# A change to a kernel

A Trainium2 kernel in raw Bass. Each change is traced through the code before it is run; then its result is given, and at the end why.

## The inputs

From the reference program:

~~~python
kernel_name = 'mk_gnn_preln_d1_gnn_r8_57709c'
_drawn_inputs = setup_inputs
def setup_inputs(seed: int=0):
    np.random.seed(seed)
    _w = jnp.asarray
    def _rec_inputs():
        import jax
        import jax.numpy as jnp
        _gk = jax.random.key(seed)
        x = -0.0003713 + 1 * jax.random.normal(jax.random.fold_in(_gk, 1), (12500, 128), jnp.float32)
        src = jax.random.randint(jax.random.fold_in(_gk, 2), (200000,), 0, 12500, jnp.int32)
        dst = jax.random.randint(jax.random.fold_in(_gk, 3), (200000,), 0, 12500, jnp.int32)
        _o = jnp.argsort(dst, stable=True)
        src = src[_o]
        dst = dst[_o]
        return (x, src, dst)
    x, src, dst = _rec_inputs()
    def _L0_gnn_setup():
        import jax, jax.numpy as jnp
        import numpy as np
        N, E, D, H = (12500, 75000, 128, 512)
        key = jax.random.key(seed)
        ks = jax.random.split(key, 9)
        s = 0.05
        return {'z': jax.random.normal(ks[0], (N, D), dtype=jnp.float32), 'edge_index': jax.random.randint(ks[1], (2, E), 0, N, dtype=jnp.int64), 'Wg': jax.random.normal(ks[2], (D, D), dtype=jnp.float32) * s, 'Ws': jax.random.normal(ks[3], (D, D), dtype=jnp.float32) * s, 'bg': jnp.zeros((D,), dtype=jnp.float32), 'W1': jax.random.normal(ks[4], (D, H), dtype=jnp.float32) * s, 'b1': jnp.zeros((H,), dtype=jnp.float32), 'W2': jax.random.normal(ks[5], (H, H), dtype=jnp.float32) * s, 'b2': jnp.zeros((H,), dtype=jnp.float32), 'W3': jax.random.normal(ks[6], (H, D), dtype=jnp.float32) * s, 'b3': jnp.zeros((D,), dtype=jnp.float32)}
    _L0_gnn_all = _L0_gnn_setup()
    _L0_gnn_in = {k: v for k, v in _L0_gnn_all.items() if k in ('Wg', 'Ws', 'bg', 'W1', 'b1', 'W2', 'b2', 'W3', 'b3')}
    del _L0_gnn_all
    return {'x': x, 'src': src, 'dst': dst, 'L0_gnn_Wg': _L0_gnn_in['Wg'], 'L0_gnn_Ws': _L0_gnn_in['Ws'], 'L0_gnn_bg': _L0_gnn_in['bg'], 'L0_gnn_W1': _L0_gnn_in['W1'], 'L0_gnn_b1': _L0_gnn_in['b1'], 'L0_gnn_W2': _L0_gnn_in['W2'], 'L0_gnn_b2': _L0_gnn_in['b2'], 'L0_gnn_W3': _L0_gnn_in['W3'], 'L0_gnn_b3': _L0_gnn_in['b3']}
def setup_inputs(seed=0):
    import zlib
    import numpy as np
    out = dict(_drawn_inputs(seed))
    spreads = {'L0_gnn_bg': (0.0, 0.1),
     'L0_gnn_b1': (0.0, 0.1),
     'L0_gnn_b2': (0.0, 0.1),
     'L0_gnn_b3': (0.0, 0.1)}
    factors = {}
    for name, (base, spread) in spreads.items():
        noise = np.random.default_rng([zlib.crc32(name.encode()), seed]).standard_normal(out[name].shape)
        drawn = base * np.exp(spread * noise) if base else spread * noise
        out[name] = jnp.asarray(drawn.astype(out[name].dtype))
    for name, factor in factors.items():
        out[name] = (out[name] * factor).astype(out[name].dtype)
    return out
~~~

## The kernel

This version passes the check below. Parts that the changes do not touch are left out, as marked.

~~~python
from contextlib import ExitStack
import numpy as np
import concourse.bass as bass
from concourse import mybir
ALU = mybir.AluOpType
ACT = mybir.ActivationFunctionType
AX = mybir.AxisListType
F32 = mybir.dt.float32
F16 = mybir.dt.float16
I32 = mybir.dt.int32
P = 128
TP = 127
ROWS = 22
ROWS_OF = 98
# ... lines 15 to 22 stand in the diff
RW = 258
LOT = 1
OPEN_LOTS = 48
LOT_NS = 1000
BLK = 256
SUB = 128
# ... lines 29 to 35 stand in the diff
CT = TH // UCH
CQ = TH // 4
COUNTED = [*range(CQ), *range(2 * CQ, TH // 2)]
HALF = P // 2
PIECE = 6
WIDEST = 7
# ... lines 42 to 52 stand in the diff
EPS = 1e-5
def at(eng, sem, value):
    if not isinstance(value, int) or value > 0:
        eng.wait_ge(sem, value)
def wait_alone(eng, sem, value, passed):
    eng.wait_ge(sem, value)
    eng.sem_inc(passed)
def gnn_program(nc, x, src, dst, Wg, Ws, bg, W1, b1, W2, b2, W3, b3, out):
    N, D = x.shape
    E = src.shape[0]
    H = W1.shape[1]
    HC = H // P
    NT = BLK // P
    TILES = -(-E // P)
    BLOCKS = -(-N // BLK)
    SUBS = BLOCKS * NT
    UNITS = BLOCKS - PB
# ... lines 70 to 83 left out
    MEAN_BUFS = 4
    HI = ROWS_OF // 2
    HG = HI + HI % 2
    PAIRS = -(-HI // 2)
    NP = 2 * WSLOTS
# ... lines 89 to 108 stand in the diff
        ORDER += PERIODS[n][1]
        if n in EXTRA_BEHIND:
            EXTRA[n] = ((2 * pool + 2, 2 * pool + 3), pool)
            ORDER.append(pool)
            pool += 1
    LAST_UNIT, LAST_POOL = len(ORDER), len(ORDER) + 1
    ORDER += [BLOCKS - 1, PB - 1]
    PLACE = {m: k for k, m in enumerate(ORDER)}
    assert sorted(ORDER) == list(range(BLOCKS))
    with ExitStack() as ctx:
        def sb(name, shape, dt):
            return ctx.enter_context(nc.sbuf_tensor(name, shape, dt))
        def sem(name):
            return ctx.enter_context(nc.semaphore(name))
# ... lines 123 to 185 left out
        arena = sb("arena", [P, ARENA], F16)
        A_LB = HI * RW
        A_COUNT = A_LB + UT * HG
        A_EARLIER = A_COUNT + UT // 2 * HG
        A_PAY = A_EARLIER + NT * TH * TH
        A_OHR = A_PAY + 2 * UT * HI
        A_W = A_OHR + 2 * NT * CT * HALF
        unit_msgs = arena[:, 0:A_LB].rearrange("p (g w) -> p g w", w=RW)
# ... lines 194 to 197 left out
        counted = arena[:, A_COUNT:A_EARLIER].rearrange("p (h x) -> p h x", h=NT)
        group_count = arena[:, A_COUNT:A_EARLIER].rearrange("p (h t g) -> p h t g", h=NT, g=HG)
        earlier = arena[:, A_EARLIER:A_PAY].rearrange("p (h d t) -> p h d t", h=NT, t=TH)
        earlier_by_sum = arena[:, A_EARLIER:A_PAY].rearrange("p (h s x) -> p h s x", h=NT, s=2)
        oh_pay = arena[:, A_PAY:A_OHR].rearrange("p (t k g) -> p t k g", k=2, g=HI)
        group_rows = group16[:].rearrange("p (h k t) -> p h k t", h=NT, k=2)
        group_of = group_rows[:, :, 1]
        group_before = bass.AP(tensor=group_of.tensor, offset=0, ap=[group_of.ap[0], [2 * TH, NT], [1, TH], [1, TH]])
        oh_rank = arena[:, A_OHR:A_W].rearrange("p (b h t w) -> p b h t w", b=2, h=NT, t=CT)
        wide = arena[:, A_W:A_W + WSLOTS * WIDEST * BLK].rearrange("p (s g d) -> p s g d", s=WSLOTS, d=BLK)
        wide_l = arena[:, A_W:A_W + WSLOTS * WIDEST * BLK].rearrange("p (s g j w) -> p s g j w", s=WSLOTS, g=WIDEST, j=2)
        assert A_EARLIER <= A_W - HI * P and A_PAY <= A_W - HI * P + PIECE * P and A_OHR <= A_W - HI * P + 6 * PIECE * P
# ... lines 210 to 219 stand in the diff
        onehot = sb("onehot", [P, 2, W, P], F16)
        mask = onehot[:].rearrange("p b j w -> p (b j w)")[:, 0:TILES]
        own_pair = sb("own_pair", [P, 3, 2, BLK], F16)
        hown_odd = sb("hown_odd", [P, BLK], F32)
        xblk = sb("xblk", [P, 3, NT, D], F32)
        SLOTS = 3
        h2T = dense[:, 0:HC * BLK].rearrange("p (c n) -> p c n", c=HC)
        h3T = dense[:, HC * BLK:2 * HC * BLK].rearrange("p (c n) -> p c n", c=HC)
        hownT, meanT, h1T = (dense[:, (2 * HC + k) * BLK:(2 * HC + k + 1) * BLK] for k in range(3))
        count = arena[:, 0:2 * BLK].bitcast(F32)
        share = arena[:, 2 * BLK:4 * BLK].bitcast(F32)
        gen_tblk = arena[:, 4 * BLK:4 * BLK + NT * 2 * D].rearrange("p (t d) -> p t d", t=NT)
# ... lines 232 to 295 left out
        base_made = sem("base_made")
        split_done = sem("split_done")
        codes_split = sem("codes_split")
# ... lines 299 to 308 left out
        q_done = sem("q_done")
# ... lines 310 to 313 left out
        codes_out = sem("codes_out")
        codes_in = sem("codes_in")
# ... lines 316 to 391 left out
        def table_whole(eng):
            for s in range(2):
                eng.wait_ge(table_in[s], 16 * sum(len(chunk_parts(c)) for c in range(s, TC, 2)))
# ... lines 395 to 418 left out
        def behind(n):
            return EXTRA[n][1] if n in EXTRA else PERIODS[n + 1][1][0]
# ... lines 421 to 426 left out
        block = ctx.enter_context(nc.Block())
        @block.sync
        def _(sp):
            for c in range(TC):
                first, end = CHUNKS[c]
                for lo, hi, rows_of_x in x_parts(c):
                    sp.dma_start(xin[lo:hi, first:end], rows_of_x).then_inc(x_in[c], 16)
# ... lines 434 to 448 left out
            for c in range(TC):
                sp.wait_ge(pair_ready, c + 1)
                for lo, hi, first, end in chunk_parts(c):
                    sp.dma_start(chunk_of(t_rows, t_last, lo, hi, first, end), tab[lo:hi, first:end]).then_inc(table_in[c % 2], 16)
                if c == 0:
                    sp.dma_start(table[N:BLOCKS * BLK, :], tab[0:BLOCKS * BLK - N, 0]).then_inc(pad_in, 16)
# ... lines 455 to 462 left out
            def held(buf, t, n):
# ... lines 464 to 468 left out
            def load_table(m):
                for t, n, inc in parts_of(m):
                    sp.dma_start(held(gen_tblk, t, n), rows(table, m, t, n)).then_inc(gen_tblk_in, inc)
            def load_x(m, slot, xsem):
                for t, n, inc in parts_of(m):
                    sp.dma_start(held(xblk[:, slot], t, n), rows(x, m, t, n)).then_inc(xsem, inc)
            def store_block(m, k):
                sp.wait_ge(oblk_ready, k + 1)
                for t, n, inc in parts_of(m):
                    sp.dma_start(rows(out, m, t, n), held(oblk, t, n)).then_inc(out_in, inc)
# ... lines 479 to 501 left out
            def finish_block(k):
                slot, _use = slot_use(k)
                store_and_load(ORDER[k], k, slot, ORDER[k + SLOTS] if k + SLOTS < BLOCKS else None)
            for k in range(SLOTS):
# ... lines 506 to 511 stand in the diff
                for m in blocks:
                    finish_block(PLACE[m])
                if n in EXTRA:
                    finish_block(PLACE[EXTRA[n][1]])
            finish_block(LAST_UNIT)
            finish_block(LAST_POOL)
# ... lines 518 to 522 left out
        @block.gpsimd
        def _(pool):
# ... lines 525 to 542 left out
            for c in range(TC):
                s = c % 2
                _first, _rows, held = chunk_rows(c)
# ... lines 546 to 578 left out
        def _(pe):
# ... lines 580 to 604 left out
            def begin_sums(s):
                assert lots["given"] + OPEN_LOTS >= STEP_LOTS * s + (2 * GT + GT) // LOT
                at(pe, mean_done, s)
                for g in range(2 * s + 1 if s else 0, 2 * s + 3):
                    pe.wait_ge(gathered[g % RG], 16 * GT * (g // RG + 1))
                pe.wait_ge(onehot_ready, s + 1)
                if s == 0:
                    return None
                return pe.value_load(lead_row[0:1, s:s + 1], min_val=0, max_val=REACH)
            def sum_tiles(s, lead, tiles):
                for j in tiles:
                    mm = nc.tensor.matmul(main_ps[:, 0:2 * D + 1], onehot[:, s % 2, j, :],
                                          ring_column(window_slot(s, lead, j)), start=(j == 0), stop=(j == W - 1))
                    if s:
                        lots["summed"] = STEP_LOTS * (s - 1) + min(j + 1, 2 * GT) // LOT
                    pace(mm, 114, j == W - 1)
                    if j == W - 1:
                        mm.then_inc(seg_done, 1)
            def segment(s):
                sum_tiles(s, begin_sums(s), range(W))
# ... lines 625 to 636 left out
            def turn(k):
                turn_rows(k, *mean_of(ORDER[k]))
# ... lines 639 to 645 left out
            def place_chunk(n, c):
                if c == 0:
                    at(pe, pair_taken, PAIRS * n)
                pe.wait_ge(oh_rank_ready, UCH * n + c + 1)
                for t in range(CT):
                    for h in range(NT):
                        mm = nc.tensor.matmul(q_ps[h * HALF:(h + 1) * HALF], oh_rank[:, c % 2, h, t],
                                              oh_pay[:, h * TH + c * CT + t].rearrange("p k g -> p (k g)"),
                                              start=(c == 0 and t == 0), stop=(c == UCH - 1 and t == CT - 1))
                        pace(mm, 45, t == CT - 1)
                mm.then_inc(q_done, 1)
            def turn_codes(n):
                pe.wait_ge(q_ready, n + 1)
                nc.tensor.transpose(qT_ps, q_sb[:], ident[:]).then_inc(qT_done, 1)
            def gather_pairs(n, pairs):
                for pr in pairs:
# ... lines 662 to 664 left out
                    for g in range(2 * pr, min(2 * pr + 2, HI)):
                        for p, (lo, hi) in enumerate(PIECES):
                            if g == lo:
                                pe.wait_ge(wide_ready, 2 * NP * n + p + 1)
                            if lo <= g < hi:
                                piece, k = p, g - lo
                        if g % 2 == 0 and g >= 4:
                            pe.wait_ge(pair_taken, PAIRS * n + g // 2 - 1)
                        to = unit_ps[pr % 2][:, g % 2 * 2 * D:(g % 2 + 1) * 2 * D]
                        for j in range(2):
                            mm = nc.tensor.matmul(to, wide_l[:, piece % WSLOTS, k, j, :], tab[:, row_of(g, j), :],
                                                  start=(j == 0), stop=(j == 1))
                            pace(mm, 117, (g % 2 == 1 or g == HI - 1) and j == 1)
                    mm.then_inc(pair_done, 1)
            def sum_unit(n, pieces, last=False):
                for p in pieces:
# ... lines 681 to 687 stand in the diff
                        for h in range(NT):
                            mm = nc.tensor.matmul(unit_ps[h][:, 0:2 * D + 1],
                                                  wide[h * HALF:(h + 1) * HALF, (NP + p) % WSLOTS, g - lo, 0:P],
                                                  unit_msgs[h * HALF:(h + 1) * HALF, g, 0:2 * D + 1],
                                                  start=(g == 0), stop=(g == HI - 1))
                            pace(mm, 58, g == hi - 1)
                    mm.then_inc(sum_done, 1)
            def layer1(m, k, again=False):
                w = width(m)
                if not again:
                    pe.wait_ge(own_added, k + 1)
                pe.wait_ge(pre_ready, k + 1)
                nc.tensor.matmul(l1_ps[:, 0:w], ws[:], hown[0 if again else k % 2][:, 0:w], start=True, stop=False)
                if again:
                    pe.wait_ge(gen_mean_ready, k - BLOCKS + 1)
                nc.tensor.matmul(l1_ps[:, 0:w], wg[:], meanT[:, 0:w], start=False, stop=True).then_inc(l1_done, 1)
            def layer2(m, k, beside=None, paced=True):
# ... lines 705 to 715 left out
            def layer3(m, k, beside=None, paced=True):
                w = width(m)
                for c in range(HC):
                    for q in range(HC):
                        if c == 0 and q % 2 == 0:
                            pe.wait_ge(h2_ready, HC * k + q + 2)
                        if c >= 2 and q == 0:
                            pe.wait_ge(h3_ready, HC * k + c - 1)
# ... lines 724 to 731 left out
            def layer4(k, carried=0, beside=None, paced=True):
                at(pe, oblk_ready, k)
                at(pe, carry_taken, carried)
                for t in range(NT):
                    for q in range(HC):
                        if t == 0 and q in (0, HC - 1):
                            pe.wait_ge(h3_ready, HC * k + (HC if q else HC - 1))
# ... lines 739 to 746 left out
            def general_sums(m):
                wait_alone(pe, gen_counting, m + 1, pe_passed)
                def sum_tile(t, n):
                    first = isinstance(t, int) and t == 0
                    last = isinstance(t, int) and t == TILES - 1
# ... lines 752 to 754 left out
                    for half in range(2):
                        nc.tensor.matmul(gen_sum_ps, ring_tiles[:, 0, half * D:(half + 1) * D], to_nodes,
                                         start=(first and half == 0), stop=(last and half == 1))
                    nc.tensor.matmul(gen_count_ps, ones16[:], to_nodes, start=first, stop=last
                                     ).then_inc(gen_seg, 1)
                over_all_tiles(pe, m, sum_tile)
            def dense_block(m, k):
                pe.wait_ge(pre_ready, k)
                pe.wait_ge(gen_tblk_in, 16 * NT * (k - BLOCKS + 1))
                turn_own().then_inc(pre_turned, 1)
                layer1(m, k, True)
                layer2(m, k, paced=False)
                layer3(m, k, paced=False)
# ... lines 768 to 781 stand in the diff
                following = PERIODS[n + 1][1][0]
                leads = {}
                def beside_layer3(slot):
                    sum_tiles(steps[0], leads[0], range(min(AHEAD + 2 * slot, W), min(AHEAD + 2 * slot + 2, W)))
                    if slot == 8:
                        leads[1] = begin_sums(steps[1])
                    if slot >= 8:
                        sum_tiles(steps[1], leads[1], range(min(3 * (slot - 8), W), min(3 * (slot - 7), W)))
                    if slot == HC * HC - 1:
                        turn(PLACE[following])
                leads[0] = begin_sums(steps[0])
                sum_tiles(steps[0], leads[0], range(AHEAD))
                layer2(block, k)
                layer3(block, k, beside_layer3)
# ... lines 796 to 823 stand in the diff
                lead = begin_sums(steps[0])
                sum_tiles(steps[0], lead, range(AHEAD))
                layer2(first, k)
                gather_pairs(n, range(2))
                def beside_first(slot):
                    if AHEAD + slot < W:
                        sum_tiles(steps[0], lead, [AHEAD + slot])
                    if slot == CARRY_SLOT:
                        carry_groups(n + 1)
                    if slot == TURN_SLOT:
                        turn(k + 1)
                    pr = 2 + sum(PAIRS_BETWEEN[:slot])
# ... lines 836 to 839 left out
                def beside_out(slot):
                    if slot % 2:
                        sum_tiles(steps[1], lead, [slot // 2])
                    if slot == NT * HC - 1:
                        for c in range(UCH):
                            place_chunk(n + 1, c)
# ... lines 846 to 855 left out
            def last_period(n):
                steps, (first, unit) = PERIODS[n]
                k = PLACE[first]
                leads = {}
                def beside_first(slot):
                    if slot == TURN_SLOT:
                        turn(k + 1)
                    pr = 2 + sum(PAIRS_BETWEEN[:slot])
# ... lines 864 to 872 left out
                def beside_out(slot):
                    if slot == HC:
                        turn(LAST_POOL)
# ... lines 876 to 894 left out
                layer2(PB - 1, LAST_POOL)
                layer3(PB - 1, LAST_POOL)
                layer4(LAST_POOL)
# ... lines 898 to 901 left out
            carry_groups(0)
            for c in range(UCH):
                place_chunk(0, c)
            turn_codes(0)
# ... lines 906 to 915 stand in the diff
                elif n < UNITS - 1:
                    period(n)
                else:
                    last_period(n)
                if n in EXTRA:
                    extra_block(n)
            assert lots["given"] == LOTS - OPEN_LOTS
# ... lines 923 to 929 left out
        def _(act):
# ... lines 931 to 936 left out
            def norm_scale(c):
                s = c % 2
                _first, rows, held = chunk_rows(c)
# ... lines 940 to 977 left out
            def take_rows(k):
                act.wait_ge(pre_turned, k + 1)
                nc.scalar.copy(meanT, mean_ps).then_inc(pre_ready, 1)
# ... lines 981 to 983 left out
            def after_layer1(m, k):
                w = width(m)
                act.wait_ge(l1_done, k + 1)
                nc.scalar.activation(h1T[:, 0:w], l1_ps[:, 0:w], ACT.Relu, bias=bgc[:, 0:1],
                                     scale=1 / SCALE).then_inc(h1_ready, 1)
            def after_layer2(m, k):
                w = width(m)
                for c in range(HC):
                    if c % 2 == 0:
                        act.wait_ge(l2_done, HC // 2 * k + c // 2 + 1)
                    nc.scalar.activation(h2T[:, c, 0:w], l2_ps[c][:, 0:w], ACT.Tanh, bias=b1c[:, c:c + 1]
                                         ).then_inc(h2_ready, 1)
            def after_layer3(m, k, cs=range(HC)):
                w = width(m)
                for c in cs:
                    act.wait_ge(l3_done, HC * k + c + 1)
                    nc.scalar.activation(h3T[:, c, 0:w], l3_ps[c][:, 0:w], ACT.Tanh, bias=b2c[:, c:c + 1]
                                         ).then_inc(h3_ready, 1)
            def take_pairs(n, pairs):
                for pr in pairs:
                    act.wait_ge(pair_done, PAIRS * n + pr + 1)
                    if pr == 0:
                        at(act, sum_done, NP * n)
                    wide_of = min(2, HI - 2 * pr)
                    nc.scalar.copy(unit_msgs[:, 2 * pr:2 * pr + wide_of, 0:2 * D],
                                   unit_ps[pr % 2][:, 0:wide_of * 2 * D].rearrange("p (g d) -> p g d", d=2 * D)
                                   ).then_inc(pair_taken, 1)
            def take_carry(n):
                act.wait_ge(carry_done, n + 1)
                at(act, picked_ready, 2 * n)
                nc.scalar.copy(carry16[:], carry_ps).then_inc(carry_taken, 1)
            def take_q(n):
                act.wait_ge(q_done, UCH * (n + 1))
                at(act, qd_held, n)
                nc.scalar.copy(q_sb[:, 0:2 * HI], q_ps).then_inc(q_ready, 1)
            def take_codes(n):
# ... lines 1020 to 1064 stand in the diff
                after_layer3(block, PLACE[block])
                begin_block(PERIODS[n + 1][1][0])
            take_carry(0)
            take_q(0)
            take_codes(0)
# ... lines 1070 to 1080 stand in the diff
                begin_block(m)
                after_layer2(m, k)
                after_layer3(m, k)
            def again(m, k):
                take_own(k)
                after_layer1(m, k)
                after_layer2(m, k)
                after_layer3(m, k)
            with act.If(is_general(act)):
                again_over_blocks(act, again)
        @block.vector
        def _(dve):
# ... lines 1093 to 1099 left out
            def norm_stats(c):
                s = c % 2
                _first, rows, held = chunk_rows(c)
# ... lines 1103 to 1135 left out
            def make_bases():
# ... lines 1137 to 1139 left out
                nc.vector.tensor_scalar(code_ptr[:, 0:1], threshold[:], 1.0 / SUB, 1.0, ALU.mult, ALU.add
                                        ).then_inc(base_made, 1)
                dve.wait_ge(base_made, 1)
# ... lines 1143 to 1145 left out
                nc.vector.tensor_scalar(before16[:], node16[:, 0:P], code_ptr[:, 0:1], None, ALU.is_gt
                                        ).then_inc(base_made, 1)
                dve.wait_ge(base_made, 2)
# ... lines 1149 to 1154 left out
            def take_leads():
# ... lines 1156 to 1161 left out
                nc.vector.tensor_scalar(unit_row[:, 0:2 * NT], unit_reach[:, 0:2 * NT], float(FIRST_UC - TH), None, ALU.min)
                nc.vector.tensor_scalar(unit_row[:, 2 * NT:NT * UNITS], unit_reach[:, 2 * NT:NT * UNITS], float(UC - TH), None, ALU.min
                                        ).then_inc(lead_ready, 1)
                nc.vector.tensor_scalar(lead_row[:], reach_row, 0.0, float(REACH), ALU.max, ALU.min
                                        ).then_inc(lead_ready, 1)
                dve.wait_ge(lead_ready, 2)
                read_unit_lead(0)
# ... lines 1169 to 1175 stand in the diff
                dve.wait_ge(split_done, done + 2)
                nc.vector.scalar_tensor_tensor(out=rest, in0=row, scalar=-float(ROWS_OF), in1=sources, op0=ALU.mult, op1=ALU.add
                                               ).then_inc(split_done, 1)
                dve.wait_ge(split_done, done + 3)
                nc.vector.tensor_scalar(odd, rest, 1, 7, ALU.bitwise_and, ALU.logical_shift_left)
                nc.vector.tensor_scalar(part, rest, 1, None, ALU.logical_shift_right).then_inc(split_done, 1)
                dve.wait_ge(split_done, done + 4)
                nc.vector.tensor_copy(group_all[:, lo:hi], part)
                nc.vector.scalar_tensor_tensor(out=code_all[:, lo:hi], in0=odd, scalar=1.0, in1=row,
                                               op0=ALU.add, op1=ALU.add).then_inc(codes_split, 1)
                dve.wait_ge(codes_split, part_no + 1)
            def spread_onehot(s, dsts):
                b = s % 2
                held = rel_ps[:, b]
                at(dve, onehot_ready, s - 1)
                nc.vector.tensor_scalar(held, dsts, base_tab[:, s:s + 1], None, ALU.subtract).then_inc(rel_held, 1)
# ... lines 1192 to 1195 left out
            leads, unit_leads = {}, {}
# ... lines 1197 to 1201 left out
            def make_onehot(s):
                spread_onehot(s, dst_all[:, bass.ds(leads[s] + window_first(s), W)] if s else dst_all[:, 0:W])
                if s + 1 < STEPS:
                    read_lead(s + 1)
            def finish(s):
# ... lines 1207 to 1218 left out
                if s >= MEAN_BUFS:
                    dve.wait_ge(pre_turned, PLACE[(s - MEAN_BUFS) // NT] + 1)
                nc.vector.scalar_tensor_tensor(out=mean_rows[:, s % MEAN_BUFS], in0=low, scalar=sub_share[:, b:b + 1],
                                               in1=high_part[:, b], op0=ALU.mult, op1=ALU.add).then_inc(mean_done, 1)
            def place_edges(n):
# ... lines 1224 to 1248 left out
            def count_groups(n):
                at(dve, carry_done, n)
                nc.vector.tensor_tensor(counted, hits_by_count[:, :, 0], hits_by_count[:, :, 1], ALU.add
                                        ).then_inc(group_count_ready, 1)
                dve.wait_ge(group_count_ready, 2 * n + 1)
                nc.vector.tensor_tensor(counted[:, :, 0:CQ * HG], counted[:, :, 0:CQ * HG], counted[:, :, CQ * HG:2 * CQ * HG],
                                        ALU.add).then_inc(group_count_ready, 1)
            def count_earlier(n):
                at(dve, wide_ready, 2 * NP * (n - 1) + 1)
                nc.vector.tensor_tensor(earlier, group_of.unsqueeze(2).to_broadcast([P, NT, TH, TH]), group_before, ALU.is_equal
                                        ).then_inc(earlier_ready, 1)
                dve.wait_ge(earlier_ready, 3 * n + 1)
                nc.vector.tensor_tensor(earlier_by_sum[:, :, 0], earlier_by_sum[:, :, 0], earlier_by_sum[:, :, 1], ALU.add
                                        ).then_inc(earlier_ready, 1)
                dve.wait_ge(earlier_ready, 3 * n + 2)
                nc.vector.tensor_reduce(earlier_sum[:].rearrange("p (h t) -> p h t", h=NT),
                                        earlier[:, :, 0:TH // 2].rearrange("p h d t -> p h t d"), AX.X, ALU.add
                                        ).then_inc(earlier_ready, 1)
            def load_edges(n):
                at(dve, wide_ready, 2 * NP * (n - 1) + 6)
                for k in range(2):
                    ins = nc.vector.tensor_tensor(oh_pay[:, :, k], hits[:, :, 0:HI],
                                                  place_ps[:, 1 + k].unsqueeze(2).to_broadcast([P, UT, HI]), ALU.mult)
                ins.then_inc(oh_pay_ready, 1)
                dve.wait_ge(oh_pay_ready, n + 1)
            def rank_edges(n):
# ... lines 1275 to 1286 left out
            def spread_ranks(n, chunks):
                for c in chunks:
                    at(dve, wide_ready, 2 * NP * (n - 1) + 7 + c)
                    at(dve, q_done, UCH * n + max(c - 1, 0))
                    nc.vector.tensor_tensor(oh_rank[:, c % 2],
                                            iota16[:, 0:HALF].unsqueeze(1).unsqueeze(1).to_broadcast([P, NT, CT, HALF]),
                                            rank_by_half[:, :, c * CT:(c + 1) * CT].unsqueeze(3).to_broadcast([P, NT, CT, HALF]),
                                            ALU.is_equal).then_inc(oh_rank_ready, 1)
            def take_wide(n, p):
                if p < WSLOTS:
                    at(dve, sum_done, NP * (n - 1) + WSLOTS + p + 1)
                elif p < NP + WSLOTS:
                    dve.wait_ge(pair_done, PAIRS * n + -(-PIECES[p - WSLOTS][1] // 2))
                else:
                    dve.wait_ge(sum_done, NP * n + p - WSLOTS - NP + 1)
            def match_codes(n, pieces):
                for p in pieces:
                    lo, hi = PIECES[p]
# ... lines 1305 to 1312 left out
            def match_nodes(n, pieces):
                for p in pieces:
                    lo, hi = PIECES[p]
                    take_wide(n, NP + p)
                    nc.vector.tensor_tensor(wide[:, (NP + p) % WSLOTS, 0:hi - lo, 0:P],
                                            node16[:, 0:P].unsqueeze(1).to_broadcast([P, hi - lo, P]),
                                            qd_ps[:, lo:hi].unsqueeze(2).to_broadcast([P, hi - lo, P]), ALU.is_equal
                                            ).then_inc(wide_ready, 1)
            def take_nodes(n):
                dve.wait_ge(q_ready, n + 1)
                at(dve, wide_ready, 2 * NP * n)
                nc.vector.tensor_copy(qd_ps, q_sb[:, HI:2 * HI]).then_inc(qd_held, 1)
                dve.wait_ge(qd_held, n + 1)
            def finish_unit(n):
                dve.wait_ge(sum_done, NP * (n + 1))
# ... lines 1328 to 1337 left out
                if n:
                    dve.wait_ge(pre_turned, PLACE[PB + n - 1] + 1)
# ... lines 1340 to 1344 left out
            def mean(m, k, total, number):
# ... lines 1346 to 1349 left out
                nc.vector.reciprocal(share[:, 0:w], count[:, 0:w]).then_inc(share_ready, 1)
# ... lines 1351 to 1353 left out
            def add_own(k):
                slot, use = slot_use(k)
                dve.wait_ge(own_in[slot], 16 * 2 * use)
                at(dve, l1_done, k - 1)
                nc.vector.tensor_tensor(hown[k % 2], own_pair[:, slot, 0], own_pair[:, slot, 1], ALU.add).then_inc(own_added, 1)
            def residual(k):
                slot, use = slot_use(k)
                if k == 0:
                    dve.wait_ge(weights_in, 16 * 9)
                dve.wait_ge(xblk_in[slot], 16 * NT * use)
                add_residual(k, slot)
# ... lines 1365 to 1369 left out
                at(dve, out_in, 16 * NT * k)
                nc.vector.tensor_tensor(oblk[:], out_ps, xblk[:, slot], ALU.add).then_inc(oblk_ready, 1)
            def step(s):
                finish(s)
# ... lines 1374 to 1394 stand in the diff
            def extra_block(n):
                steps, block = EXTRA[n]
                k = PLACE[block]
                add_own(k + 1)
                step(steps[0])
                step(steps[1])
                residual(k)
            def last_period(n):
                steps, (first, _unit) = PERIODS[n]
                k = PLACE[first]
                match_codes(n, [4, 5, 6])
                add_own(k + 1)
# ... lines 1407 to 1416 left out
            def period(n):
# ... lines 1418 to 1427 left out
                finish(steps[0])
                rank_edges(n + 1)
                spread_ranks(n + 1, range(UCH))
                if steps[0] + 2 < STEPS:
                    make_onehot(steps[0] + 2)
                residual(k)
                add_own(k + 2)
                step(steps[1])
                match_nodes(n, range(WSLOTS))
                residual(k + 1)
                match_nodes(n, range(WSLOTS, NP))
                begin_unit(n + 1)
# ... lines 1440 to 1448 stand in the diff
            norm_shift(0)
            norm_stats(1)
            norm_shift(1)
            for c in range(1, TC - 1):
# ... lines 1453 to 1461 left out
            split_sources(0, 0, FIRST_UC)
            take_leads()
            nc.vector.tensor_copy(iota_ps, iota16[:, 0:HG]).then_inc(base_made, 1)
            dve.wait_ge(base_made, 3)
            place_edges(0)
            count_groups(0)
            count_earlier(0)
# ... lines 1469 to 1491 stand in the diff
                elif n < UNITS - 1:
                    period(n)
                else:
                    last_period(n)
                if n in EXTRA:
                    extra_block(n)
            dve.wait_ge(unit_mean_done, NT * UNITS)
            dve.wait_ge(mean_done, STEPS)
            nc.vector.tensor_reduce(total[:], counts[:], AX.X, ALU.add).then_inc(total_ready, 1)
            residual(LAST_UNIT)
# ... lines 1502 to 1525 left out
def kernel(**inputs):
# ... lines 1527 to 1530 left out
    for name in _INS:
        a = np.ascontiguousarray(inputs[name])
        arrays[f"in_{name}_dram"] = a
        args.append(nc.dram_tensor(f"in_{name}_dram", a.shape, mybir.dt.from_np(a.dtype), kind="ExternalInput").ap())
    args.append(nc.dram_tensor("out_0_dram", tuple(inputs['x'].shape), F32, kind="ExternalOutput").ap())
# ... lines 1536 to 1538 left out
~~~

## The check

Each version is built for the chip and then run in the instruction-level simulator with its race detector on. The run must end, and the outputs must be finite and agree with the reference within bounds. A version can fail by a data race, a semaphore race, a deadlock, NaN or inf, wrong values, a read of memory that it has not written, or a refusal by the build. The simulator fills memory that was never written with NaN and refuses most reads of bytes that still belong to an earlier tile.

## Change 1, to the kernel above

~~~diff
--- before.py
+++ after.py
@@ -15,8 +15,8 @@
 LAST_OF = 54
 CHUNKS = ((0, 10), (10, 32), (32, 54), (54, 72), (72, 88), (88, 98))
 POOL_ROWS = (6, 12, 12, 10, 9, 5)
-EDGES_BEHIND = 4
-CAST_BEHIND = 4
+EDGES_BEHIND = 3
+CAST_BEHIND = 3
 GT = 8
 RG = 8
 RING = RG * GT
@@ -29,7 +29,7 @@
 W = 18
 REACH = 22
 PB = 28
-EXTRA_BEHIND = (2, 4, 7, 9, 12, 14, 17, 19)
+EXTRA_BEHIND = (3, 6, 9, 12, 15, 17, 19)
 TH = 18
 UT = 2 * TH
 UCH = 2
@@ -42,11 +42,12 @@
 WSLOTS = 4
 FIRST_UC = 100
 PAIRS_BETWEEN = (1, 1, 2, 1, 2, 2, 1, 2, 1, 1, 2, 1, 2, 1, 1, 2)
-PAIRS_ALONE = (2, 2, 2, 2, 2, 2, 2, 2, 2, 2, 2, 1, 0, 0, 0, 0)
+PAIRS_ALONE = (0, 0, 0, 0, 0, 0, 1, 1, 2, 2, 2, 2, 2, 2, 2, 2)
 AHEAD = 18
 CARRY_SLOT = 6
 TURN_SLOT = 13
-CARRY_ALONE = 3
+CARRY_ALONE = 10
+SPLITS = 2
 ARENA = 29320
 SCALE = 1024.0
 FAR = 32.0
@@ -89,20 +90,21 @@
     PIECES = [(p * PIECE, (p + 1) * PIECE if p < NP - 1 else HI) for p in range(NP)]
     UT0 = PB * BLK * E // (N * P) - 20
     UC = IC * P - UT0
-    assert D == P and UNITS - 2 + len(EXTRA_BEHIND) == PB - 1 and 1 < EXTRA_BEHIND[0] and EXTRA_BEHIND[-1] < UNITS - 1
+    assert D == P and UNITS + len(EXTRA_BEHIND) == PB and 1 < EXTRA_BEHIND[0] and EXTRA_BEHIND[-1] < UNITS - 1
     assert TP * ROWS_OF + LAST_OF == N and ODD and EDGES_BEHIND < TC and 2 * HI <= P and ROWS_OF % 2 == 0 and TP == P - 1
     assert all(lo % 2 == hi % 2 == 0 and hi - lo <= ROWS for lo, hi in CHUNKS) and LAST_OF in [hi for _lo, hi in CHUNKS]
-    assert max(hi - lo for lo, hi in PIECES) == WIDEST and PAIRS == 2 + sum(PAIRS_BETWEEN) == 2 + sum(PAIRS_ALONE) and len(PAIRS_BETWEEN) == HC * HC
+    assert max(hi - lo for lo, hi in PIECES) == WIDEST and PAIRS == 2 + sum(PAIRS_BETWEEN) > sum(PAIRS_ALONE) and len(PAIRS_BETWEEN) == HC * HC
     assert RG == 8 and TILES > 3 * 512 and TILES - 512 * 3 <= 512
     assert 8 * GROUPS - W == 16 * (STEPS - 1) - 16 + REACH
     def window_first(s):
         return 16 * s - 16
     def is_unit(m):
         return m >= PB
-    PERIODS, EXTRA, ORDER, pool = [((), [])], {}, [], 0
+    PERIODS, EXTRA, ORDER, pool = [((0, 1), [PB])], {}, [PB], 0
     for n in range(1, UNITS):
         if n == 1:
-            PERIODS.append(((0, 1), [PB]))
+            PERIODS.append(((2, 3), [0]))
+            pool = 1
         else:
             PERIODS.append(((2 * pool + 2, 2 * pool + 3), [pool, PB + n - 1]))
             pool += 1
@@ -210,10 +212,9 @@
         assert A_OHR + NT * CT * HALF <= A_W - HI * P + PIECES[6][1] * P
         assert HG % 2 == 0 and TH % 2 == 0 and A_W + WSLOTS * WIDEST * BLK <= ARENA
         hval = arena[:, 4 * ROWS * 13:4 * ROWS * 13 + 4 * ROWS * (D + 2)].bitcast(F32).rearrange("p (s r d) -> p s r d", s=2, r=ROWS)
-        SPLIT = 2 * max(FIRST_UC, UC - FIRST_UC)
-        split = [arena[:, k * SPLIT:(k + 1) * SPLIT].bitcast(I32) for k in range(6)]
-        split_first = [arena[:, A_PAY + 2 * k * FIRST_UC:A_PAY + 2 * (k + 1) * FIRST_UC].bitcast(I32) for k in range(6)]
-        assert 6 * SPLIT <= A_LB and FIRST_UC < UC and 4 * ROWS * (13 + D + 2) <= A_LB and 12 * FIRST_UC <= A_OHR - A_PAY
+        SPLIT = -(-(UC - FIRST_UC) // SPLITS)
+        split = [arena[:, A_PAY + 2 * k * SPLIT:A_PAY + 2 * (k + 1) * SPLIT].bitcast(I32) for k in range(5)]
+        assert FIRST_UC <= SPLIT < UC - FIRST_UC and 4 * ROWS * (13 + D + 2) <= A_LB and 10 * SPLIT <= A_OHR - A_PAY
         norm = arena[:, 0:4 * ROWS * 13].bitcast(F32)
         stats = norm[:, 0:6 * ROWS].rearrange("p (s r k) -> p s r k", s=2, k=3)
         sdev, scale, shift = (norm[:, k * ROWS:(k + 2) * ROWS].rearrange("p (s r) -> p s r", s=2) for k in (20, 22, 24))
@@ -506,6 +507,7 @@
                 load_first(ORDER[k], k)
             spread_codes(0)
             spread_codes(1)
+            finish_block(0)
             for n, (_steps, blocks) in list(enumerate(PERIODS))[1:]:
                 if n < UNITS - 1:
                     spread_codes(n + 1)
@@ -681,7 +683,7 @@
                     lo, hi = PIECES[p]
                     if p == 0:
                         pe.wait_ge(pair_taken, PAIRS * (n + 1))
-                        if not last:
+                        if n and not last:
                             pe.wait_ge(qlT_ready, n + 2)
                     pe.wait_ge(wide_ready, 2 * NP * n + NP + p + 1)
                     for g in range(lo, hi):
@@ -768,14 +770,32 @@
                 layer4(k, paced=False)
             def end_period(n):
                 following = behind(n)
-                if is_unit(following):
-                    sum_unit(n, range(NP))
-                else:
-                    before_turn = WSLOTS if n == 1 else 0
-                    sum_unit(n, range(before_turn))
-                    turn(PLACE[following])
-                    sum_unit(n, range(before_turn, NP))
-                    layer1(following, PLACE[following])
+                turn(PLACE[following])
+                sum_unit(n, range(NP))
+                layer1(following, PLACE[following])
+            def first_block():
+                steps, (block,) = PERIODS[0]
+                following = PERIODS[1][1][0]
+                leads = {}
+                def beside_layer3(slot):
+                    if slot == 7:
+                        leads[1] = begin_sums(steps[1])
+                    if slot >= 7:
+                        sum_tiles(steps[1], leads[1], range(min(2 * (slot - 7), W), min(2 * (slot - 6), W)))
+                def beside_out(slot):
+                    if slot == NT * HC - 1:
+                        for c in range(UCH):
+                            place_chunk(1, c)
+                turn(0)
+                layer1(block, 0)
+                leads[0] = begin_sums(steps[0])
+                sum_tiles(steps[0], leads[0], range(W))
+                layer2(block, 0)
+                layer3(block, 0, beside_layer3)
+                layer4(0, 2, beside_out)
+                turn(PLACE[following])
+                turn_codes(1)
+                layer1(following, PLACE[following])
             def extra_block(n):
                 steps, block = EXTRA[n]
                 k = PLACE[block]
@@ -796,28 +816,29 @@
                 layer4(k, n + 2)
                 layer1(following, PLACE[following])
             def period_alone(n):
-                steps, (unit,) = PERIODS[n]
-                k = PLACE[unit]
-                if steps:
-                    segment(steps[0])
-                turn(k)
-                layer1(unit, k)
-                layer2(unit, k)
-                gather_pairs(n, range(2))
+                steps, (block,) = PERIODS[n]
+                k = PLACE[block]
+                following = behind(n)
+                behind_layers = sum(PAIRS_ALONE)
                 def beside_alone(slot):
                     if slot == CARRY_ALONE:
                         carry_groups(n + 1)
-                    pr = 2 + sum(PAIRS_ALONE[:slot])
+                    pr = sum(PAIRS_ALONE[:slot])
                     gather_pairs(n, range(pr, pr + PAIRS_ALONE[slot]))
-                    if slot in (12, 13):
-                        place_chunk(n + 1, slot - 12)
-                    if slot == 15:
-                        turn_codes(n + 1)
-                layer3(unit, k, beside_alone)
+                layer2(block, k)
+                layer3(block, k, beside_alone)
                 layer4(k, n + 2)
-                if steps:
-                    segment(steps[1])
-                end_period(n)
+                gather_pairs(n, range(behind_layers, PAIRS))
+                segment(steps[0])
+                for c in range(UCH):
+                    place_chunk(n + 1, c)
+                turn_codes(n + 1)
+                sum_unit(n, range(WSLOTS))
+                segment(steps[1])
+                sum_unit(n, range(WSLOTS, WSLOTS + 2))
+                turn(PLACE[following])
+                sum_unit(n, range(WSLOTS + 2, NP))
+                layer1(following, PLACE[following])
             def period(n):
                 steps, (first, unit) = PERIODS[n]
                 k = PLACE[first]
@@ -906,10 +927,8 @@
             gather_pairs(0, range(PAIRS // 2 + 1))
             carry_groups(1)
             gather_pairs(0, range(PAIRS // 2 + 1, PAIRS))
-            for c in range(UCH):
-                place_chunk(1, c)
-            turn_codes(1)
-            end_period(0)
+            sum_unit(0, range(NP))
+            first_block()
             for n in range(1, UNITS):
                 if n == 1:
                     period_alone(n)
@@ -1020,45 +1039,48 @@
                 act.wait_ge(qT_done, n + 1)
                 at(act, codes_out, 16 * n)
                 nc.scalar.copy(qlT[:], qT_ps).then_inc(qlT_ready, 1)
+            def period_alone(n):
+                _steps, (block,) = PERIODS[n]
+                k = PLACE[block]
+                pr = 0
+                after_layer2(block, k)
+                for slot, count in enumerate(PAIRS_ALONE):
+                    if slot % HC == HC - 1:
+                        after_layer3(block, k, [slot // HC])
+                    if slot == CARRY_ALONE:
+                        take_carry(n + 1)
+                    take_pairs(n, range(pr, pr + count))
+                    pr += count
+                take_pairs(n, range(pr, PAIRS))
+                take_q(n + 1)
+                take_codes(n + 1)
+                begin_block(behind(n))
             def period(n):
-                _steps, blocks = PERIODS[n]
-                first, k = blocks[0], PLACE[blocks[0]]
-                if is_unit(first):
-                    take_rows(k)
-                    after_layer1(first, k)
+                _steps, (first, unit) = PERIODS[n]
+                k = PLACE[first]
                 after_layer2(first, k)
                 take_pairs(n, range(2))
                 pr = 2
-                alone = is_unit(first)
-                for slot, count in enumerate(PAIRS_ALONE if alone else PAIRS_BETWEEN):
+                for slot, count in enumerate(PAIRS_BETWEEN):
                     if slot % HC == HC - 1:
                         after_layer3(first, k, [slot // HC])
-                    if slot == (CARRY_ALONE if alone else CARRY_SLOT) and n < UNITS - 1:
+                    if slot == CARRY_SLOT and n < UNITS - 1:
                         take_carry(n + 1)
-                    if slot == TURN_SLOT and not alone:
+                    if slot == TURN_SLOT:
                         take_rows(k + 1)
                     take_pairs(n, range(pr, pr + count))
                     pr += count
-                    if slot == 13 and alone:
-                        take_q(n + 1)
-                if alone:
+                after_layer1(unit, k + 1)
+                if n < UNITS - 1:
+                    take_q(n + 1)
                     take_codes(n + 1)
-                else:
-                    unit = blocks[1]
-                    after_layer1(unit, k + 1)
-                    if n < UNITS - 1:
-                        take_q(n + 1)
-                        take_codes(n + 1)
-                    after_layer2(unit, k + 1)
-                    after_layer3(unit, k + 1)
+                after_layer2(unit, k + 1)
+                after_layer3(unit, k + 1)
                 if n < UNITS - 1:
-                    end_period(n)
+                    begin_block(behind(n))
             def begin_block(m):
                 take_rows(PLACE[m])
                 after_layer1(m, PLACE[m])
-            def end_period(n):
-                if not is_unit(behind(n)):
-                    begin_block(behind(n))
             def extra_block(n):
                 _steps, block = EXTRA[n]
                 after_layer2(block, PLACE[block])
@@ -1070,11 +1092,18 @@
             take_pairs(0, range(PAIRS // 2 + 1))
             take_carry(1)
             take_pairs(0, range(PAIRS // 2 + 1, PAIRS))
+            begin_block(PERIODS[0][1][0])
+            after_layer2(PERIODS[0][1][0], 0)
+            after_layer3(PERIODS[0][1][0], 0)
             take_q(1)
+            take_rows(1)
             take_codes(1)
-            end_period(0)
+            after_layer1(PERIODS[1][1][0], 1)
             for n in range(1, UNITS):
-                period(n)
+                if n == 1:
+                    period_alone(n)
+                else:
+                    period(n)
                 if n in EXTRA:
                     extra_block(n)
             for m, k in ((BLOCKS - 1, LAST_UNIT), (PB - 1, LAST_POOL)):
@@ -1169,7 +1198,7 @@
             def split_sources(part_no, lo, hi):
                 done = 4 * part_no
                 sources = idx_all[:, UT0 + lo:UT0 + hi]
-                odd, scaled_up, row, rest, part, code = (held[:, 0:hi - lo] for held in (split if part_no else split_first))
+                odd, scaled_up, row, rest, part = (held[:, 0:hi - lo] for held in split)
                 nc.vector.tensor_scalar(scaled_up, sources, 42800.0, None, ALU.mult).then_inc(split_done, 1)
                 dve.wait_ge(split_done, done + 1)
                 nc.vector.tensor_scalar(row, scaled_up, 22, None, ALU.logical_shift_right).then_inc(split_done, 1)
@@ -1374,21 +1403,22 @@
                 if s + 2 < STEPS:
                     make_onehot(s + 2)
             def period_alone(n):
-                steps, (unit,) = PERIODS[n]
+                steps, (block,) = PERIODS[n]
+                k = PLACE[block]
                 match_codes(n, [4])
                 count_earlier(n + 1)
                 match_codes(n, [5])
                 load_edges(n + 1)
                 match_codes(n, [6, 7])
-                finish(steps[0])
                 rank_edges(n + 1)
                 spread_ranks(n + 1, range(UCH))
-                make_onehot(steps[1])
                 match_nodes(n, range(WSLOTS))
-                residual(PLACE[unit])
-                add_own(PLACE[unit] + 1)
+                add_own(k + 1)
+                residual(k)
+                finish(steps[0])
+                match_nodes(n, range(WSLOTS, WSLOTS + 2))
                 finish(steps[1])
-                match_nodes(n, range(WSLOTS, NP))
+                match_nodes(n, range(WSLOTS + 2, NP))
                 make_onehot(steps[0] + 2)
                 make_onehot(steps[1] + 2)
                 begin_unit(n + 1)
@@ -1440,9 +1470,6 @@
             def begin_unit(n):
                 take_nodes(n)
                 finish_unit(n - 1)
-                if n == 1:
-                    place_edges(n + 1)
-                    count_groups(n + 1)
                 match_codes(n, range(WSLOTS))
             make_bases()
             norm_stats(0)
@@ -1469,23 +1496,33 @@
             load_edges(0)
             rank_edges(0)
             spread_ranks(0, range(UCH))
+            nc.vector.memset(unit_msgs[:, :, 2 * D:2 * D + 1], 1.0).then_inc(base_made, 1)
             place_edges(1)
             count_groups(1)
+            make_onehot(0)
+            make_onehot(1)
             take_nodes(0)
-            split_sources(1, FIRST_UC, UC)
-            nc.vector.memset(unit_msgs[:, :, 2 * D:2 * D + 1], 1.0).then_inc(base_made, 1)
-            match_codes(0, range(WSLOTS + 1))
+            match_codes(0, range(NP))
+            add_own(0)
+            match_nodes(0, range(NP))
             count_earlier(1)
-            match_codes(0, [5])
+            finish_unit(0)
             load_edges(1)
-            match_codes(0, [6, 7])
             rank_edges(1)
+            finish(0)
             spread_ranks(1, range(UCH))
-            match_nodes(0, range(WSLOTS))
-            add_own(0)
-            make_onehot(0)
-            match_nodes(0, range(WSLOTS, NP))
-            begin_unit(1)
+            finish(1)
+            add_own(1)
+            residual(0)
+            dve.wait_ge(q_done, UCH * 2)
+            for part in range(SPLITS):
+                split_sources(part + 1, FIRST_UC + part * SPLIT, min(FIRST_UC + (part + 1) * SPLIT, UC))
+            make_onehot(2)
+            make_onehot(3)
+            place_edges(2)
+            count_groups(2)
+            take_nodes(1)
+            match_codes(1, range(WSLOTS))
             for n in range(1, UNITS):
                 if n == 1:
                     period_alone(n)
~~~

### Trace

1. Hunks in the diff's order.
   - `EDGES_BEHIND`/`CAST_BEHIND` go from 4 to 3. This shifts the opening schedule.
   - `EXTRA_BEHIND` now has 7 entries.
   - `PAIRS_ALONE`, `CARRY_ALONE` and `SPLITS = 2` change the pairs and carry of period 1, and the source splitting.
   - The asserts and `PERIODS`/`ORDER` change: unit 28 is now block 0 of the order with steps 0 and 1, and pool block 0 is period 1 with steps 2 and 3.
   - `split` moves from `arena[0:A_LB]` to `arena` at `A_PAY`, with five buffers of `SPLIT` int32.
   - SP gains `finish_block(0)` after `spread_codes(1)`.
   - PE: `sum_unit` skips the `qlT_ready` wait at n = 0, `end_period` and `period_alone` are rewritten, and `first_block` is added.
   - ACT: `period_alone` is added, `end_period` is removed, and `period` and the opening change.
   - DVE: `period_alone` and `begin_unit` change. The opening moves the memset of `unit_msgs`, `make_onehot`, `finish`, `residual(0)` and `split_sources`.

2. Order arithmetic. BLOCKS = 49, PB = 28, UNITS = 21, and 21 + 7 = 28 satisfies the new assert. `ORDER` starts [28, 0]. Period 2 adds [1, 29] with steps 4 and 5. Pools taken by the end are 1 + 19 + 7 = 27, so period 20 ends with unit 47 and the last pair is 48 and 27. The list is complete. Pool 26 runs steps 54 and 55, the last of 56 for 28 pool blocks of two.

3. Pair counts. `PAIRS_BETWEEN` sums to 23, so PAIRS = 25. `PAIRS_ALONE` sums to 18, and 25 > 18 holds. PE gathers 18 pairs beside layer 3 and then `range(18, 25)`. ACT takes the same 18, then `take_pairs(n, range(pr, PAIRS))`. Both put the carry at slot 10, before that slot's pairs. The counts agree.

4. Does the opening deadlock?
   - DVE `match_codes(0, range(NP))` waits for `pair_done` from piece 4 on, and PE gathers those pairs as pieces arrive.
   - `match_nodes(0, ...)` pieces 4 to 7 wait for `sum_done` 1 to 4. PE's `sum_unit(0, range(NP))` needs `wide_ready` 9 to 12 first, which pieces 0 to 3 supply.
   - With the old wait, PE would need `qlT_ready` 2 before `first_block`, while `turn_codes(1)` stands inside it. `if n and not last` removes that cycle.
   - `turn(0)` belongs to unit 28, and `finish_unit(0)` comes after `sum_done` 8.
   - `place_chunk(1, c)` needs `oh_rank_ready` 3 and 4, issued before `residual(0)`.
   - `finish(1)` needs segment 1, which `beside_layer3` completes: slot 15 covers range(16, 18).
   No cycle appears.

5. Period 1.
   - PE `segment(2)` needs `onehot_ready` 3 and `mean_done` 2, both from the opening.
   - DVE `residual(1)` needs layer 4, which PE issues first. It also needs `out_in` 32 from `finish_block(0)`, queued before `spread_codes(2)`.
   - DVE `match_nodes(1, ...)` pieces 4 and 5 wait for `sum_done` 9 and 10, from `sum_unit(1, range(4))`.
   - `finish(3)` needs `segment(3)`, which needs `mean_done` 3 from `finish(2)`, earlier on DVE.
   - Pieces 6 and 7 wait for `sum_done` 11 and 12, given before PE's `turn(2)` needs `mean_done` 4.
   This closes too.

6. Arena offsets, in fp16 elements, with HI = 49, HG = 50, UT = 36 and CT = 9.
   - A_LB = 49·258 = 12642. A_COUNT = 12642 + 1800 = 14442. A_EARLIER = 14442 + 900 = 15342. A_PAY = 15342 + 648 = 15990.
   - A_OHR = 15990 + 3528 = 19518. A_W = 19518 + 2304 = 21822.
   - The wide slots end at 28990, below 29320.
   - UT0 = 896 - 20 = 876. IC is not printed; 13 columns of 128 would give UC = 788 and SPLIT = 344. The asserts `FIRST_UC <= SPLIT` and `10 * SPLIT <= 3528` bound SPLIT to 100..352. The buffers span 15990 to at least 16990, and to 19430 at SPLIT = 344.

7. Who else owns 15990 to 19430? The payload `oh_pay` does, and `dve.wait_ge(q_done, UCH * 2)` shows that PE has read unit 1's payload. That closes the conflict with PE.

   A second owner shows in the asserts: `A_EARLIER <= A_W - HI * P and A_PAY <= A_W - HI * P + PIECE * P and A_OHR <= A_W - HI * P + 6 * PIECE * P`. A region of HI·P = 6272 elements ends at A_W, so it spans 15550 to 21822. Its size fits one replicated code per message, 49 groups of 128.

   The DVE waits match it piece by piece. `count_earlier(n)` waits for `2 * NP * (n - 1) + 1`, `load_edges` for `+ 6`, and `spread_ranks` for `+ 7 + c`. Each waits for `match_codes(n - 1)` to finish the pieces under its bytes. The defining line itself is left out, but the asserts and waits fix the region.

8. When are unit 1's codes written there? The chain is `q_done` 4, ACT `take_q(1)`, PE `turn_codes(1)`, ACT `take_codes(1)` with `qlT_ready` 2, then SP `spread_codes(1)`, whose DMAs pass through `codes_out` and `codes_in`. In that chain `take_rows(1)` waits for `pre_turned` 2, that is PE's `turn(1)`, which rests on `finish(0)` and `finish(1)`. Both are issued on DVE before the split.

   PE's `layer4` and `layer1(0, 1)` rest on earlier increments as well: `own_added` 2 comes from `add_own(1)`, also before. No printed step of that chain needs `split_done` 5 or later, or `codes_split` 2 or 3.

9. Does anything order the new splits against that DMA? DVE runs `dve.wait_ge(q_done, UCH * 2)` and then two parts. Each writes `scaled_up`, `row`, `rest`, `odd` and `part` from A_PAY on, and reads them back across several waits.

   `q_done` 4 is the same event that frees the code chain. From there, DVE writes to 15990..19430 and the SP DMA writes to 15550..21822 run on separate branches. The DVE wait on codes arrives only in `match_codes(1, range(WSLOTS))`, after the split. The previous kernel kept its second split in `arena[0:A_LB]`, below 15550, and ran it during unit 0. The move to A_PAY creates the overlap.

   The body of `spread_codes` is left out, so a wait there on a later DVE event cannot be excluded by sight. The older layout gave it no need for one: `q_done` already covered `oh_rank` and `oh_pay`. A DMA waits on nothing but its issuing sequencer, as the Trainium skill's DMA page states, so luck in latency is no order. If the DMA lands early, the split reads corrupted scratch. If it lands before a late split write, the codes of pieces 0 to about 5 are lost.

10. Correction on part 0: `split_sources(0, 0, FIRST_UC)` also uses A_PAY. It precedes `place_edges(0)` and every code DMA, so it is ordered.

11. Reuse between parts. Part 2 starts after `dve.wait_ge(codes_split, 2)`, whose increment sits on the last op of part 1, behind the `group_all` copy on the in-order DVE. `done = 4 * part_no` gives 4 and 8, which agrees with four increments per part.

12. Moved memset of `unit_msgs[:, :, 256]`. It strides over 0..12642, where `norm` and `hval` (12584 elements) lived. It now stands before `take_nodes(0)`, whose `q_ready` wait used to precede it. Whether other engines still read `hval` there rests on left-out lines, so it stays open as a possible second race. PE's read of the ones column follows `wide_ready`, given later by DVE, so the data is there.

13. The `lots` assertions depend on left-out `pace` lines. Step 1 needs at most 40 of the 48 opening lots if STEP_LOTS is 16. No failure is shown.

14. Weighing. The queue waits close without a cycle and the counts fit. The fault that the printed lines support is the new split scratch at A_PAY lying inside the replicated-code region while unit 1's code DMA is released by the same `q_done` 4. It holds on every schedule unless an unseen wait orders it. The memset is possible but undecided. The forecast is a data race reported in the opening.

Verdict before the run: it fails with a data race (chance of passing: 21 in 100).

### Result

The version failed with a data race.

~~~text
RaceCondition: Single-core race (core 0)
WRITE(arena) without proper synchronization with prior op READ(arena) which is DVE instruction #203, but this WRITE is only synchronized with DVE instructions through #193. The current op is SDMA packets on HWDGE queue of SP (qSPDynamicHW) engines 0,1,2,3,4,5,6,7,8,9,10,11,12,13,14,15 (#59 on engine 0).
Prior Instruction I-26562 : DVE TensorScalarPtr out=[dt.float16@code_all_set+100:[[788, 128], [1, 344]]] in=[dt.int32@arena_set+7995:[[14660, 128], [1, 344]], 1, dt.int32@arena_set+8683:[[14660, 128], [1, 344]]] op0=AluOpType.add reverse0=False op1=AluOpType.add reverse1=False apply_transpose=False is_tensor_scalar_addr=False is_scalar_tensor_tensor=True is_tensor_tensor_scan=False negate_second_output=False  update:S[codes_split]++1
Current Instruction I-126 :  SP DMACopy wait:S[codes_out]>=32 out=[dt.float16@arena_set+15550:[[29320, 128], [1, 6272]]] in=[dt.float16@unit_codes_set:[[0, 128], [1, 6272]]] queue=qSPDynamicHW mode=Copy oob_is_err=True cce_op=AluOpType.bypass single_packet=False ant_dge_precooked=True  update:S[codes_in]+=16
~~~

## Trying a fix

Step 9 found it: I-26562 reads part 1's scratch at `arena` 15990 (int32 7995) while I-126, `spread_codes(1)`, writes 15550..21822. SP must wait for the last split's `codes_split`, count `SPLITS + 1`; this keeps the new order and layout.

~~~diff
--- before.py
+++ after.py
@@ -507,4 +507,5 @@
                 load_first(ORDER[k], k)
             spread_codes(0)
+            sp.wait_ge(codes_split, SPLITS + 1)
             spread_codes(1)
             finish_block(0)
~~~

Count 3 comes with part 2's last op, so every scratch read and write precedes the code DMA. Both parts wait only for `q_done` 4 and their own counts; the first DVE need for unit 1's codes is `match_codes(1, range(WSLOTS))`, afterwards. Thus no cycle, and an added wait removes no existing order. `finish_block(0)` moves behind the splits, but `residual(1)` comes later too. The remaining risk is a later fault in period 1 or left-out lines. Chance of passing: 80 in 100.

The patched version passed the check.

The run confirms that the added wait cures the reported race and closes no cycle; the patched version was not run on a chip. It gives up the overlap of unit 1's code DMA with the splits, and holds `finish_block(0)` back as well, which the race did not require. That no DVE line needs those codes before `match_codes(1, range(WSLOTS))` was partly a guess at left-out lines; the passing run agrees.

## Why change 1 failed

Two accesses to the same bytes, at least one of them a write, need an order; the check's race detector demands it. Before the change, distance protected the second split: its scratch lay in `arena[0:A_LB]`, below the code DMA's range, so it needed no edge to that DMA. Part 0 at `A_PAY` preceded every code DMA.

A chip would be exposed too: the Trainium skill's architecture overview says engines synchronize only through semaphores. Early codes corrupt the scratch, or late scratch writes destroy landed codes. Not run.

The trace in hindsight. The forecast was right. Steps 7 to 9 decided it: the destination inferred from asserts and waits, the code chain, and the missing edge from the split. The message confirms step 6's guess of 13 columns (UC = 788, SPLIT = 344) and step 7's region of 6272 elements at 15550, whose defining line was left out. It also settles step 9's doubt: the unseen body of `spread_codes` supplies no wait that orders the DMA behind the split. Step 12's memset doubt and step 13's `lots` doubt rested on left-out lines; the patch touches neither the memset nor the pacing, and the patched version passes the check.

To carry over. When scratch moves to another part of a shared arena, list every other access to the new bytes, DMA destinations included, and look for an order between each and the scratch accesses, in one direction or the other. A wait that clears one earlier owner, here `q_done`, may be the same event that releases the next.
